# A change to a kernel

A Trainium2 kernel in raw Bass. Each change is traced through the code before it is run; then its result is given, and at the end why.

## The inputs

From the reference program:

~~~python
kernel_name = 'mk_gnn_resnorm_d4_gnn_r32_20a787'
~~~

The reference program's inputs, by name, type and shape:

~~~text
x: float32 [6250, 64]
src: int32 [100000]
dst: int32 [100000]
edge_attr_32: float32 [100000, 32]
edge_type_2: int32 [100000]
L0_gnn_relation_emb: float32 [2, 64]
L0_gnn_att_w: float32 [128, 1]
L0_gnn_att_b: float32 [1]
L0_gnn_W_w: float32 [64, 64]
L0_gnn_W_b: float32 [64]
L1_gnn_W_std: float32 [64, 64]
L1_gnn_a_src_std: float32 [64]
L1_gnn_a_dst_std: float32 [64]
L1_gnn_b_std: float32 [64]
L1_gnn_W_skip: float32 [128, 64]
L1_gnn_a_src_skip: float32 [64]
L1_gnn_a_dst_skip: float32 [64]
L1_gnn_b_skip: float32 [64]
L2_gnn_Wq: float32 [64, 64]
L2_gnn_bq: float32 [64]
L2_gnn_Wk: float32 [64, 64]
L2_gnn_bk: float32 [64]
L2_gnn_Wf: float32 [64, 64]
L2_gnn_bf: float32 [64]
L3_gnn_Wq: float32 [3, 64, 64]
L3_gnn_Wk: float32 [3, 64, 64]
L3_gnn_Wv: float32 [3, 64, 64]
L3_gnn_Wo: float32 [3, 64, 64]
L3_gnn_We: float32 [3, 32, 4]
L3_gnn_Wem: float32 [3, 160, 32]
L3_gnn_bem: float32 [3, 32]
L3_gnn_gn: float32 [3, 64]
L3_gnn_bn: float32 [3, 64]
L3_gnn_ge: float32 [3, 32]
L3_gnn_be: float32 [3, 32]
~~~

## The kernel

This version passes the check below. Parts that the changes do not touch are left out, as marked.

~~~python
from contextlib import ExitStack, contextmanager
import math
import numpy as np
import concourse.bass as bass
from concourse import mybir
F32 = mybir.dt.float32
I32 = mybir.dt.int32
BF16 = mybir.dt.bfloat16
ALU = mybir.AluOpType
ACT = mybir.ActivationFunctionType
AX = mybir.AxisListType
P = 128
N, E, D, DE, NH = 6250, 100000, 64, 32, 4
C = -(-N // P)
NP = P * C
K = 28
CHUNKS = 28
KT = K * CHUNKS
EP = P * KT
LOOPS = CHUNKS // 2
BIG = 1.0e30
REP = 4
# ... lines 23 to 35 left out
class Signals(dict):
    def __init__(self, nc, ctx, prefix, names, pairs):
        self.all = []
        for n in names.split():
            self[n] = ctx.enter_context(nc.semaphore(prefix + n))
            self.all.append(self[n])
        for n in pairs.split():
# ... lines 43 to 67 left out
class Phase:
# ... lines 69 to 76 left out
    def shared(self, name, first, then):
        piece = self.sbuf(name, [P, max(words(first), words(then))])
        return views(piece, first), views(piece, then)
# ... lines 80 to 84 left out
def phase(nc):
    with ExitStack() as ctx:
# ... lines 87 to 89 left out
        with nc.Block(no_gpsimd_drain=True) as block:
            @block.gpsimd
            def _(gp):
                gp.dma_reset()
                for first, last in runs(h.num for h in s.sems):
                    gp.sem_clear(range(first, last + 1))
# ... lines 96 to 105 left out
def bc(ap, n):
    return ap.unsqueeze(len(ap.shape)).to_broadcast([*ap.shape, n])
def mid(ap, n):
    return ap.unsqueeze(1).to_broadcast([ap.shape[0], n, ap.shape[1]])
# ... lines 110 to 119 left out
def start(nc, g, a):
    with phase(nc) as ph:
# ... lines 122 to 124 left out
        later.update(pairs)
        later["b_rows"] = ph.sbuf("b_rows", [P, 2, K, D])[:]
        banks = ph.psum("banks", [P, 8, 512])[:]
        ph.now = ph.block(drained=False)
        ready = prepare(nc, g, a, ph, banks, work, halves, later["b_rows"])
        layer0_edges(nc, g, a, ph, banks, later, ready)
def prepare(nc, g, a, ph, banks, tiles, halves, b_rows):
    s = ph.signals("dst_loaded loaded hist_done dve_link pool_link pe_done zeros_set zeroed b_zeroed acc_zeroed ready "
                   "first_rows firsts_ready", "onehot_ready onehot_used", prefix="start_")
    dst_i, lo_i, src_i, typ_i, kpos = (tiles[n].bitcast(I32) for n in "dst_i lo_i src_i typ_i kpos".split())
    dst_f, lo_f, hi_f, work = (tiles[n] for n in "dst_f lo_f hi_f work".split())
    lo_i, src_i, typ_i, kpos = (x[:, 0:KT] for x in (lo_i, src_i, typ_i, kpos))
    lo_f, hi_f, work = (x[:, 0:KT] for x in (lo_f, hi_f, work))
    lo_hot, hi_hot, iota_w = (halves[n].bitcast(BF16) for n in "lo_hot hi_hot iota_w".split())
# ... lines 139 to 152 left out
    set_i = ph.sbuf("set_i", [P, CHUNKS, PICKED], I32)
    set_f = ph.sbuf("set_f", [P, CHUNKS, PICKED])
    gat_wT = ph.sbuf("gat_wT", [D, D + 2 * D])
    gat_a = ph.sbuf("gat_a", [D, 4])
    ps_hist, ps_cum, ps_tot, ps_w = (banks[:, i] for i in range(2, 6))
# ... lines 158 to 172 left out
    def _(act):
        act.wait_ge(s["zeros_set"], 1)
        act.dma_start(g.d_b64[0:EP, :].rearrange("(p k) w -> p (k w)", p=P).rearrange("p (r x) -> p r x", x=1568),
                      mid(zeros[:], KT * D // 1568)).then_inc(s["b_zeroed"], 16)
        for r in range(REP):
            act.dma_start(g.d_acc[r][0:2 * NP, :].rearrange("(p k) w -> p (k w)", p=P)
                          .rearrange("p (r x) -> p r x", x=1568),
                          mid(zeros[:], 2 * C * D // 1568)).then_inc(s["acc_zeroed"], 16)
# ... lines 181 to 195 left out
    def _(gp):
# ... lines 197 to 202 left out
        for k in range(K):
            gp.indirect_dma_start(b_rows[:, 0, k, :], None, g.d_x[:, :],
                                  offset(dst_i[:, 1 + k:2 + k])).then_inc(s["first_rows"], 16)
        gp.wait_ge(s["first_rows"], 16 * K)
    @block.vector
    def _(v):
        link = Link(v, s["dve_link"])
# ... lines 210 to 215 left out
        link(nc.vector.tensor_copy(iota_w[:], bc(g.iota[:], K)))
# ... lines 217 to 224 left out
        with v.Fori(0, LOOPS) as t:
            for b in range(2):
                cols = bass.ds((2 * t + b) * K, K)
                v.wait_ge(s["onehot_used"][b], t + 1)
                nc.vector.tensor_tensor(lo_hot[:, b], iota_w[:], mid(lo_b[:, cols], P), ALU.is_equal)
                nc.vector.tensor_tensor(hi_hot[:, b], iota_w[:, 0:C, :], mid(hi_b[:, cols], C),
# ... lines 231 to 235 left out
        link(nc.vector.tensor_scalar(g.ident[:], g.iota[:], g.pcol[:, 0:1], None, ALU.is_equal))
# ... lines 237 to 268 left out
        link(nc.vector.memset(g.in_set[:], 0.0))
        link(nc.vector.memset(g.set_row[:], 0.0))
        columns = hi_f.rearrange("p (c k) -> p c k", k=K)[:, :, K - PICKED:]
        link(nc.vector.tensor_scalar(set_i[:], columns, 37.0 / P, None, ALU.mult))
        link(nc.vector.tensor_scalar(set_i[:], set_i[:], 8, None, ALU.logical_shift_right))
        link(nc.vector.tensor_scalar(set_f[:], set_i[:], float(SET), None, ALU.mult))
        link(nc.vector.scalar_tensor_tensor(g.in_set[:, 0:CHUNKS, :], columns, 1.0 / P, set_f[:],
                                            ALU.mult, ALU.subtract))
        link(nc.vector.tensor_tensor(g.set_row[:, 0:CHUNKS, :], set_f[:],
                                     lo_f.rearrange("p (c k) -> p c k", k=K)[:, :, K - PICKED:], ALU.add))
# ... lines 279 to 284 left out
        link(nc.vector.tensor_reduce(bnd[:, 0:1], work[:], AX.X, ALU.min))
# ... lines 286 to 292 left out
        link(nc.vector.tensor_reduce(bnd[:, 4:5], g.same[:, 0:KT], AX.X, ALU.min))
# ... lines 294 to 296 left out
        link(nc.vector.tensor_copy(g.gat_w[:, 0, D:D + 2], ps_w[:, 0:2]))
        link(nc.vector.tensor_copy(g.gat_w[0:D, 1, D:D + 2], ps_w[0:D, 2:4]))
    @block.tensor
    def _(pe):
        for b in range(2):
            pe.sem_inc(s["onehot_used"][b], 1)
        pe.wait_ge(s["dve_link"], 1)
        nc.tensor.matmul(ps_hist[:, 0:C], zero_hot[:], zero_hot[:, 0:C], start=True, stop=False)
        with pe.Fori(0, LOOPS) as t:
            for b in range(2):
                pe.wait_ge(s["onehot_ready"][b], t + 1)
                for k in range(K):
                    mm = nc.tensor.matmul(ps_hist[:, 0:C], lo_hot[:, b, :, k], hi_hot[:, b, :, k],
                                          start=False, stop=False)
                mm.then_inc(s["onehot_used"][b], 1)
# ... lines 312 to 318 left out
        nc.tensor.matmul(ps_tot[0:68, 128:256], bnd[:, 5:6].to_broadcast([P, 68]), g.ident[:],
                         start=True, stop=True)
        nc.tensor.matmul(ps_w[:, 0:2], gat_wT[:, 0:2 * D], gat_a[:, 0:2], start=True, stop=True)
        nc.tensor.matmul(ps_w[0:D, 2:4], gat_wT[:, 2 * D:], gat_a[:, 2:4],
                         start=True, stop=True).then_inc(s["pe_done"], 1)
    return s
def layer0_edges(nc, g, a, ph, banks, tiles, ready):
    BANK = 8
    SG = [(k, min(k + BANK, K)) for k in range(0, K, BANK)]
    KG = [(k, k + 4) for k in range(0, K, 4)]
    SG_BANKS = len(SG)
    SPREAD = [(f, f + MASK_ROWS) for f in range(0, D, MASK_ROWS)]
    s = ph.signals("pool_steps spread_link dve_link keys_f keys_turned pairs_ready  sums_copied "
                   "zeros_set b_turned x_spread seed_taken loaded shifted exp_done",
                   "b_loaded spread_done added0 added1 added2 added3 idx_ready pairs_used")
    b_rows, pairs, earlier, sums = (tiles[n] for n in "b_rows pairs earlier sums".split())
    b_f = ph.sbuf("b_f", [P, 2, D, K])
    key_f = ph.sbuf("key_f", [P, 2, K])
# ... lines 337 to 347 left out
    ps_key, ps_sum, ps_same = (banks[:, 0], banks[:, 1]), banks[:, 2:2 + SG_BANKS], (banks[:, 6], banks[:, 7])
# ... lines 349 to 363 left out
    def _(v):
        nc.vector.memset(ps_same[0][:, 0:MASK_ROWS * K], 0.0)
        nc.vector.memset(mask_rows(ps_same[1])[:, :, 0:1], 0.0).then_inc(s["zeros_set"], 1)
# ... lines 367 to 370 left out
        pre(nc.vector.tensor_tensor(prod[:], g.x[:], mid(relw[:, 0], C), ALU.mult))
        pre(nc.vector.tensor_reduce(dot[:], prod[:], AX.X, ALU.add))
        for ty in range(2):
            pre(nc.vector.tensor_tensor(rel_prod[:], relw[:, 2 + ty], relw[:, 1], ALU.mult))
            pre(nc.vector.tensor_reduce(rel[:, ty:ty + 1], rel_prod[:], AX.X, ALU.add))
# ... lines 376 to 381 left out
        v.sem_inc(s["seed_taken"], 1)
        with v.Fori(0, LOOPS) as t:
            for b in range(2):
# ... lines 385 to 388 left out
                nc.vector.tensor_copy(key_f[:, b], g.key[:, cols]).then_inc(s["keys_f"], 1)
                v.wait_ge(s["keys_f"], chunk + 1)
                for i, (k0, k1) in enumerate(KG):
                    v.wait_ge(s["keys_turned"], len(KG) * chunk + i + 1)
                    pr = nc.vector.tensor_tensor(
                        pairs[:, b, k0:k1, :], ps_key[i % 2][:].rearrange("p (k e) -> p k e", e=P),
                        bc(key_f[:, b, k0:k1], P), ALU.is_equal)
                    pr.then_inc(s["pairs_ready"], 1)
                v.wait_ge(s["b_turned"], chunk + 2)
                first = b_f[:, b, :, 0]
                link(nc.vector.scalar_tensor_tensor(first, g.seed[:, 0:D], g.same[:, bass.ds(chunk * K, 1)], first,
                                                    ALU.mult, ALU.add))
                for f0, f1 in SPREAD:
                    part = flat(b_f[:, b, f0:f1, :])
                    last = nc.vector.tensor_tensor_scan(part, ps_same[b][:, 0:MASK_ROWS * K], part, 0.0,
# ... lines 404 to 408 left out
                v.wait_ge(s["pairs_ready"], len(KG) * (chunk + 1))
                for k0, k1 in KG:
                    last = nc.vector.tensor_tensor(earlier[:, k0:k1, :], pairs[:, b, k0:k1, :],
                                                   mid(g.after[:], k1 - k0), ALU.mult)
                link(last)
                link(nc.vector.tensor_reduce(again[:], earlier[:], AX.X, ALU.max))
                link(nc.vector.tensor_scalar(idx_f[:], key_f[:, b], spare[:, 0:1], -1.0, ALU.subtract, ALU.mult))
                link(nc.vector.tensor_tensor(idx_f[:], idx_f[:], again[:], ALU.mult))
                link(nc.vector.tensor_tensor(idx_f[:], idx_f[:], key_f[:, b], ALU.add))
# ... lines 418 to 422 left out
    def _(pe):
        for b in range(2):
            pe.sem_inc(s["pairs_used"][b], 1)
        with pe.Fori(0, LOOPS) as t:
            for b in range(2):
                chunk = 2 * t + b
                pe.wait_ge(s["keys_f"], chunk + 1)
                for i, (k0, k1) in enumerate(KG):
                    if i >= 2:
                        pe.wait_ge(s["pairs_ready"], len(KG) * chunk + i - 1)
                    for k in range(k0, k1):
                        mm = nc.tensor.matmul(ps_key[i % 2][:, (k - k0) * P:(k - k0 + 1) * P],
                                              key_f[:, b, k:k + 1].to_broadcast([P, P]), g.ident[:],
                                              start=True, stop=True)
                    mm.then_inc(s["keys_turned"], 1)
                pe.wait_ge(s["pairs_ready"], len(KG) * (chunk + 1))
                pe.wait_ge(s["spread_done"][b], t + 1)
                pe.wait_ge(s["sums_copied"], chunk + 1)
                for i, (k0, k1) in enumerate(SG):
                    for k in range(k0, k1):
                        mm = nc.tensor.matmul(ps_sum[:, i, (k - k0) * D:(k - k0 + 1) * D],
                                              pairs[:, b, k, :], b_f[:, b, :, k], start=True, stop=True)
                mm.then_inc(s["pairs_used"][b], 1)
    @block.scalar
    def _(act):
        act.sem_inc(s["sums_copied"], 1)
        act.sem_inc(s["b_turned"], 1)
        def turn_b(chunk, b, loads):
            nc.scalar.copy(mask_rows(ps_same[b])[:, :, 1:], mid(g.same[:, bass.ds(chunk * K + 1, K - 1)], MASK_ROWS))
# ... lines 452 to 456 left out
        act.wait_ge(ready["first_rows"], 16 * K)
# ... lines 458 to 470 left out
    def _(gp):
# ... lines 472 to 481 left out
        with gp.Fori(0, LOOPS) as t:
            for b in range(2):
                chunk = 2 * t + b
                gp.wait_ge(s["idx_ready"][b], t + 1)
                gp.wait_ge(s["sums_copied"], chunk + 2)
                for k in range(K):
                    r = k % REP
                    if k >= REP:
                        gp.wait_ge(added[b][r], 16 * (PER * t + k // REP + 1))
                    else:
                        gp.wait_ge(added[1 - b][r], 16 * (PER * (t + b) + 1))
                    gp.sem_inc(s["pool_steps"], 1)
                    gp.indirect_dma_start(g.d_acc[r][:, :], offset(idx[:, b, k:k + 1]), sums[:, b, k, :], None,
                                          compute_op=ALU.add).then_inc(added[b][r], 16)
        for r in range(REP):
            for b in range(2):
                gp.wait_ge(added[b][r], 16 * (PER * LOOPS + 1))
        gp.wait_ge(s["x_spread"], 16 * C)
# ... lines 500 to 506 stand in the diff
assert SETS * SET == C
def edge_tiles(kind, update=False, clear=None, **_):
    X = COLS.get(kind, 0)
    H = NH if kind == "multi" else 1
    R = D + 2 * H
    TW = {"gat": D + 2, "dot": 2 * D, "multi": 2 * D + DE if update else 2 * D}[kind]
    BW = {"gat": 1, "dot": D, "multi": D + DE if update else D}[kind]
    EW = DE if kind == "multi" else 1
    tiles = dict(b_rows=[P, K, BW], b_f=[P, 2, BW, K], values=[P, 2, R, K], state=[P, 2, K, R],
                 prod=[P, K, D if kind != "gat" else 1], e_rows=[P, 2, K, EW],
# ... lines 517 to 523 stand in the diff
    FZ = D + H
    R = FZ + H
    table = {"gat": g.d_t66, "dot": g.d_t128, "multi": g.d_t160 if update else g.d_t128}[kind]
    TW = table.shape[1]
    v0 = TW - D if kind != "gat" else 0
    k0 = TW - 2 * D
    spread = {"gat": g.d_b1, "dot": g.d_b64, "multi": g.d_b96 if update else g.d_b64}[kind]
    BW = spread.shape[1]
    seed0 = D + 1 if kind == "gat" else 0
    states = g.d_e72 if kind == "multi" else g.d_e66
    multi = kind == "multi"
    EW = DE if multi else 1
    G4 = K // 4
    HALVES = ((0, 4), (4, G4))
    turns = 2 if update else 1
    MR = min(BW, MASK_ROWS)
    PARTS = BW // MR
    PW = MR
    HF = D // H
    if multi:
# ... lines 544 to 551 stand in the diff
    s = ph.signals("pool_steps sp_steps we_read state_init dve_link logits_done exps_done loaded e_turned e_copied "
                   "e_product we_product pre_ready gelu_done centred squared var_ready rooted tail_saved "
                   "b_loaded b_turned spread_done mask_ready factors_wide states_done states_turned zeros_set "
                   "split_hi split_rest split_mid split_done keys keys_turned hot_made cols_done cols_taken",
                   "idx_ready e_loaded gathered rows_used stored e_ready e_stored", "edge_")
    rows = rows["rows"]
    b_rows, b_f, values, state, prod, e_rows, e_T, pre, sq, zeros = (
        tiles[n] for n in "b_rows b_f values state prod e_rows e_T pre sq zeros".split())
    idx = ph.sbuf("idx", [P, 2, K], I32)
    given = ph.sbuf("given", [P, FZ])
    maxima = ph.sbuf("maxima", [P, H, K + 1])
    logits = ph.sbuf("logits", [P, H, K])
    factors = ph.sbuf("factors", [P, 2, H, K])
    first_f = ph.sbuf("first_f", [P, H])
    stat = ph.sbuf("stat", [P, 2, K])
    w_em = ph.sbuf("w_em", [P, P if update else 1])
    w_e = ph.sbuf("w_e", [P, 16])
    gs = ph.sbuf("gs", [P, 2, DE])
    prime = ph.sbuf("prime", [1, 4])
    if X:
        key_f = ph.sbuf("key_f", [P, X])
        member = ph.sbuf("member", [P, X, SET])
# ... lines 574 to 583 stand in the diff
    keep = flat(ps_keep)[:, 0:(H * FR if multi else FR) * K].rearrange("p (f k) -> p f k", k=K)
    def e_columns(b, q):
        return e_rows[:, b, 4 * q:4 * q + 4, :].rearrange("p k f -> p (k f)")
    block = ph.now
    def pairs(eng, body):
        with eng.Fori(0, LOOPS - 1 if X else LOOPS) as t:
            for b in range(2):
                body(t, b, True)
        if X:
            for b in range(2):
                body(LOOPS - 1, b, False)
    @block.sync
    def _(sp):
        if multi:
            sp.dma_start(w_e[:], a["w_e"]).then_inc(s["loaded"], 16)
            if update:
                sp.dma_start(w_em[:], a["w_em"]).then_inc(s["loaded"], 16)
# ... lines 601 to 608 left out
        with sp.Fori(0, LOOPS) as t:
            for b in range(2):
                chunk = 2 * t + b
                cols = bass.ds(chunk * K, K)
                if multi:
                    if update:
                        sp.wait_ge(s["e_stored"][b], 16 * (t + 1))
                    sp.sem_inc(s["sp_steps"], 1)
# ... lines 617 to 627 left out
        if update:
# ... lines 629 to 631 left out
    def _(gp):
        def gather(t, b, columns):
            gp.wait_ge(s["rows_used"][b], t + 1)
            gp.wait_ge(s["idx_ready"][b], t + 1)
            gp.sem_inc(s["pool_steps"], 1)
            for k in range(columns):
                gp.indirect_dma_start(rows[:, b, k, :], None, table[:, :],
                                      offset(idx[:, b, k:k + 1])).then_inc(s["gathered"][b], 16)
        if X:
            gather(0, 0, K)
            gather(0, 1, KG)
        with gp.Fori(1 if X else 0, LOOPS) as t:
            for b in range(2):
                gather(t, b, KG)
        gp.wait_ge(ready["spread_done"], 16 * C)
        gp.wait_ge(ready["seeded"], 16)
        gp.wait_ge(s["gathered"][0], 16 * (KG * LOOPS + X))
        gp.wait_ge(s["gathered"][1], 16 * KG * LOOPS)
    @block.scalar
    def _(act):
# ... lines 652 to 655 left out
        def widen_mask(start):
            nc.scalar.copy(same_w[:, :, 1:], mid(g.same[:, bass.ds(start + 1, K - 1)], MR)).then_inc(s["mask_ready"], 1)
# ... lines 658 to 660 left out
        for b in range(2):
            act.dma_start(prime[0:1, b:b + 1], g.d_x[0:1, 0:1]).then_inc(s["stored"][b], 16)
            if update:
                act.dma_start(prime[0:1, 2 + b:3 + b], g.d_x[0:1, 0:1]).then_inc(s["e_stored"][b], 16)
        if X:
            act.wait_ge(ready["result_copied"], ready["copied"])
            for c0, c1 in GROUPS:
                nc.scalar.copy(split[:, 0, c0:c1, :], g.proj[:, c0:c1, 0:TW]).then_inc(s["split_hi"], 1)
            for j, (c0, c1) in enumerate(GROUPS):
                act.wait_ge(s["split_rest"], j + 1)
                nc.scalar.copy(split[:, 1, c0:c1, :], rest[:, c0:c1, :]).then_inc(s["split_mid"], 1)
# ... lines 672 to 675 left out
        if update:
            turn_e(0)
        def one(t, b, more):
# ... lines 679 to 682 left out
            if multi and not update:
                turn_e(chunk)
            if update:
# ... lines 686 to 698 left out
            nc.scalar.activation(first_f[:], factors[:, 0, :, 0], ACT.Exp).then_inc(s["exps_done"], 1)
            for h in range(H):
                wide = nc.scalar.activation(keep[:, h * FR:(h + 1) * FR, 1:], mid(factors[:, 0, h, 1:], FR), ACT.Exp)
            wide.then_inc(s["factors_wide"], 1)
            if update:
                turn_e(2 * chunk + 2)
            act.wait_ge(s["spread_done"], (PARTS + 1) * (chunk + 1) + 1)
            turn_b(chunk + 2, b)
            act.wait_ge(s["stored"][b], 16 * (t + 1))
            act.wait_ge(s["states_done"], chunk + 1)
            nc.scalar.copy(state[:, b], values[:, b].rearrange("p f k -> p k f")).then_inc(s["states_turned"], 1)
            act.wait_ge(s["states_turned"], chunk + 3)
            act.dma_start(edge_rows(states)[:, cols, :], state[:, b]).then_inc(s["stored"][b], 16)
        pairs(act, one)
        for b in range(2):
            act.wait_ge(s["stored"][b], 16 * (LOOPS + 1))
            if update:
# ... lines 716 to 743 stand in the diff
        def turn(n, b):
            for half, (q0, q1) in enumerate(HALVES):
                if half:
                    pe.wait_ge(s["e_copied"], 2 * n + 1)
                for q in range(q0, q1):
                    mm = nc.tensor.transpose(ps_eT[:, (q - q0) * P:(q - q0 + 1) * P],
                                             e_columns(b, q), g.ident[:])
                mm.then_inc(s["e_turned"], 1)
        def old_product(chunk, b, round_, again=True):
            pe.wait_ge(s["e_loaded"][b], 16 * (round_ + 1))
            turn(2 * chunk, b)
            if again:
                pe.wait_ge(s["pre_ready"], chunk)
            for q in range(G4):
                if q % 4 == 0:
                    pe.wait_ge(s["e_copied"], 4 * chunk + q // 4 + 1)
                mm = nc.tensor.matmul(ps_em[:, q // 4, (q % 4) * P:(q % 4 + 1) * P], e_T[:, q, :],
                                      w_em[:], start=True, stop=True)
            mm.then_inc(s["e_product"], 1)
        if update:
            old_product(0, 0, 0, False)
        with pe.Fori(0, LOOPS) as t:
            for b in range(2):
                chunk = 2 * t + b
                if update:
# ... lines 769 to 771 left out
                else:
                    pe.wait_ge(s["e_loaded"][b], 16 * (t + 1))
                    turn(chunk, b)
                pe.wait_ge(s["we_read"], chunk + 1)
                for q in range(G4):
                    if q % 4 == 0:
                        pe.wait_ge(s["e_copied"], 2 * (turns * chunk + turns - 1) + q // 4 + 1)
                    mm = nc.tensor.matmul(ps_we[:, q * 16:(q + 1) * 16], e_T[:, q, :], w_e[:],
                                          start=True, stop=True)
                mm.then_inc(s["we_product"], 1)
                if update:
                    old_product(chunk + 1, 1 - b, t + b)
    LINKS = {"gat": 6, "dot": 7, "multi": 13 if update else 6}[kind] + (2 if X else 0)
    @block.vector
    def _(v):
        for b in range(2):
            nc.vector.tensor_copy(idx[:, b], g.src[:, b * K:b * K + K]).then_inc(s["idx_ready"][b], 1)
# ... lines 789 to 796 stand in the diff
                nc.vector.tensor_tensor(rest[:, c0:c1, :], g.proj[:, c0:c1, 0:TW], split[:, 0, c0:c1, :],
                                        ALU.subtract).then_inc(s["split_rest"], 1)
            for j, (c0, c1) in enumerate(GROUPS):
                v.wait_ge(s["split_mid"], j + 1)
                nc.vector.tensor_tensor(split[:, 2, c0:c1, :], rest[:, c0:c1, :], split[:, 1, c0:c1, :],
                                        ALU.subtract).then_inc(s["split_done"], 1)
        v.wait_ge(ready["spread_done"], 16 * C)
        v.wait_ge(ready["seeded"], 16)
        if clear is not None:
            nc.vector.memset(zeros[:], 0.0).then_inc(s["zeros_set"], 1)
        nc.vector.memset(maxima[:], -BIG)
        nc.vector.memset(values[:, 1], 0.0)
        nc.vector.memset(keep[:, :, 0:1], 0.0)
        if multi:
            nc.vector.memset(keep_z[:, :, 0:1], 0.0)
        nc.vector.memset(same_w[:, :, 0:1], 0.0).then_inc(s["state_init"], 1)
        for b in range(2):
            v.sem_inc(s["states_turned"], 1)
        v.sem_inc(s["we_read"], 1)
        v.wait_ge(s["state_init"], 1)
        if update:
            v.wait_ge(s["loaded"], 48)
        def spread_part(chunk, b, start, i, before):
            if i == 0:
                v.wait_ge(s["b_turned"], chunk + 1)
                first = b_f[:, b, :, 0]
                nc.vector.scalar_tensor_tensor(first, before, g.same[:, bass.ds(start, 1)], first,
                                               ALU.mult, ALU.add).then_inc(s["spread_done"], 1)
                v.wait_ge(s["spread_done"], (PARTS + 1) * chunk + 1)
                v.wait_ge(s["mask_ready"], chunk + 1)
# ... lines 827 to 841 stand in the diff
            G, B, V = rows[:, b], b_f[:, b].rearrange("p f k -> p k f"), values[:, b]
            cut_c = g.cut[:, bass.ds(chunk * K, K)]
            def spread_next(i):
# ... lines 845 to 855 stand in the diff
                    last = nc.vector.tensor_tensor(pre[:, q0:q1], G[:, q0:q1, 0:DE], B[:, q0:q1, D:D + DE], ALU.add)
                link(last)
                v.wait_ge(s["e_product"], chunk + 1)
                nc.vector.tensor_tensor(flat(pre[:]), flat(pre[:]),
                                        ps_em.rearrange("p a x -> p (a x)")[:, 0:K * DE],
                                        ALU.add).then_inc(s["pre_ready"], 1)
                for i in range(3):
                    spread_next(i)
                v.wait_ge(s["gelu_done"], chunk + 1)
                link(nc.vector.tensor_tensor(pre[:], pre[:], e, ALU.add))
                link(nc.vector.tensor_reduce(stat[:, 0], pre[:], AX.X, ALU.add))
                nc.vector.scalar_tensor_tensor(pre[:], bc(stat[:, 0], DE), -1.0 / DE, pre[:],
                                               ALU.mult, ALU.add).then_inc(s["centred"], 1)
                for i in range(3, PARTS - 1):
                    spread_next(i)
                v.wait_ge(s["squared"], chunk + 1)
                link(nc.vector.tensor_reduce(stat[:, 1], sq[:], AX.X, ALU.add))
                nc.vector.tensor_scalar(stat[:, 1], stat[:, 1], 1.0 / DE, 1e-5, ALU.mult, ALU.add).then_inc(s["var_ready"], 1)
                v.wait_ge(s["centred"], chunk + 1)
                link(nc.vector.tensor_tensor(pre[:], pre[:], mid(gs[:, 0], K), ALU.mult))
                v.wait_ge(s["rooted"], chunk + 1)
                link(nc.vector.reciprocal(stat[:, 1], stat[:, 1]))
                link(nc.vector.tensor_tensor(pre[:], pre[:], bc(stat[:, 1], DE), ALU.mult))
                nc.vector.tensor_tensor(e, pre[:], mid(gs[:, 1], K), ALU.add).then_inc(s["e_ready"][b], 1)
            if kind == "gat":
# ... lines 881 to 883 left out
            else:
# ... lines 885 to 887 left out
                link(nc.vector.tensor_reduce(logits[:].rearrange("p h k -> p k h"),
                                             prod[:].rearrange("p k (h d) -> p k h d", h=H), AX.X, ALU.add))
# ... lines 890 to 892 left out
            if multi:
                v.wait_ge(s["we_product"], chunk + 1)
                nc.vector.scalar_tensor_tensor(
                    logits[:], logits[:], 0.25, ps_we[:, 0:K * NH].rearrange("p (k h) -> p h k", h=NH),
                    ALU.mult, ALU.add).then_inc(s["we_read"], 1)
                v.wait_ge(s["we_read"], chunk + 2)
            for h in range(H):
                last = nc.vector.tensor_tensor_scan(maxima[:, h, 1:], cut_c, logits[:, h], maxima[:, h, 0:1],
                                                    ALU.add, ALU.max)
            link(last)
            nc.vector.tensor_tensor(factors[:, 1], logits[:], maxima[:, :, 1:], ALU.subtract)
            link(nc.vector.tensor_tensor(factors[:, 0], maxima[:, :, 0:K], mid(cut_c, H), ALU.add))
            nc.vector.tensor_tensor(factors[:, 0], factors[:, 0], maxima[:, :, 1:], ALU.subtract).then_inc(s["logits_done"], 1)
            if kind != "gat":
                for i in range(PARTS - 1 if update else 0, PARTS):
                    spread_next(i)
            v.wait_ge(s["logits_done"], chunk + 1)
# ... lines 910 to 916 stand in the diff
                                    weights.unsqueeze(2).to_broadcast([P, H, HF, K]),
                                    ALU.mult).then_inc(s["rows_used"][b], 1)
            before = values[:, 1 - b, 0:FZ, K - 1]
            nc.vector.tensor_tensor(given[:, 0:D].rearrange("p (h d) -> p h d", h=H),
                                    before[:, 0:D].rearrange("p (h d) -> p h d", h=H),
                                    bc(first_f[:], HF), ALU.mult)
            link(nc.vector.tensor_tensor(given[:, D:FZ], before[:, D:FZ], first_f[:], ALU.mult))
            v.wait_ge(s["rows_used"][b], t + 2)
            link(nc.vector.tensor_tensor(V[:, 0:FZ, 0], V[:, 0:FZ, 0], given[:], ALU.add))
            v.wait_ge(s["factors_wide"], chunk + 1)
            if multi:
                nc.vector.tensor_tensor_scan(flat(V[:, D:FZ, :]), flat(keep_z), flat(V[:, D:FZ, :]), 0.0,
                                             ALU.mult, ALU.add)
            for f0, f1, m in SCANS:
                last = nc.vector.tensor_tensor_scan(flat(V[:, f0:f1, :]), flat(keep[:, m:m + f1 - f0, :]),
                                                    flat(V[:, f0:f1, :]), 0.0, ALU.mult, ALU.add)
            last.then_inc(s["states_done"], 1)
            v.wait_ge(s["states_done"], chunk + 1)
# ... lines 935 to 947 stand in the diff
        v.wait_ge(s["tail_saved"], 1)
PART_BUFS = 4
TURNS = ((0, 4), (4, GC))
assert C == NG * GC and GC <= 8
def node_tiles(kind, width=D, extra=False, w_o=None, out_w=0, out=None, **_):
    R = D + 2 * (NH if kind == "multi" else 1)
    summing = kind == "sum"
    tiles = dict(agg=[P, C, D], part=[P, PART_BUFS if summing else 1, 2, REP, GC * D if summing else 1],
                 st=[P, C, 1 if summing else R], own=[P, GC, D], tmp=[P, GC, D])
    if out is None and out_w:
        tiles["out"] = [P, C, out_w]
    turned = dict(agg_T=[D + 1 if summing else D, 2 if w_o is not None else 1, GC, P],
                  rows_T=[width + (1 if extra else 0), 2, GC, P])
    return turned, tiles
def nodes(nc, g, ph, banks, turned, tiles, kind, rows=None, bias=None, gelu=False, renew=False, w_o=None, h_norm=None, copy=None,
          store=None,
          width=D, weights=None, from_sbuf=False, extra=False, out_w=0, out=None, tables=(),
          spread=None, seed=None):
    H = NH if kind == "multi" else 1
    FZ = D + H
    R = FZ + H
    states = g.d_e72 if kind == "multi" else g.d_e66
    gat, multi, summing = kind == "gat", kind == "multi", kind == "sum"
    norm = renew or not gat
# ... lines 972 to 983 left out
    place = {o: i for i, o in enumerate(order)}
# ... lines 985 to 995 left out
    agg, part, st, own, tmp = (tiles[n] for n in "agg part st own tmp".split())
    wide = ph.sbuf("wide", [P, FZ])
    mx = ph.sbuf("mx", [FZ, P + 1])
    sm = ph.sbuf("sm", [FZ, P + 1])
    fac = ph.sbuf("fac", [FZ, 2, P])
    edge_state = ph.sbuf("edge_state", [P, R])
    given = ph.sbuf("given", [P, 2, FZ])
    fac2 = ph.sbuf("fac2", [P, 2, FZ])
    both = ph.sbuf("both", [P, FZ])
# ... lines 1005 to 1013 left out
    if out is None and out_w:
        out = tiles["out"]
    ps_tails, ps_turn, ps_mix, ps_out = banks[:, 0], (banks[:, 1], banks[:, 2]), banks[:, 3], banks[:, 4:4 + NB]
    ps_t, ps_b = ps_tails[:, 0:2 * P], ps_tails[:, 2 * P:2 * P + 2 * FZ]
    fresh = rows[:, :, width - D:width] if gat and not renew else agg
    block = ph.now
    def widen(v, link, src, out):
        nc.vector.tensor_copy(out[:, 0:D].rearrange("p (h d) -> p h d", h=H), bc(src, D // H))
        link(nc.vector.tensor_copy(out[:, D:FZ], src))
# ... lines 1023 to 1055 left out
    def _(v):
        link = Link(v, s["dve_link"])
        def join():
            widen(v, link, g.tail[:, FZ:R], wide)
# ... lines 1060 to 1062 left out
            link(nc.vector.tensor_tensor_scan(mx[:, 1:], g.pass_cut[0:FZ, :], ps_t[0:FZ, P:2 * P], mx[:, 0:1],
                                              ALU.add, ALU.max))
            nc.vector.tensor_tensor(fac[:, 1], ps_t[0:FZ, P:2 * P], mx[:, 1:], ALU.subtract)
            link(nc.vector.tensor_tensor(fac[:, 0], mx[:, 0:P], g.pass_cut[0:FZ, :], ALU.add))
            nc.vector.tensor_tensor(fac[:, 0], fac[:, 0], mx[:, 1:], ALU.subtract).then_inc(s["scanned"], 1)
            v.wait_ge(s["tails_exp"], 1)
            link(nc.vector.tensor_tensor(fac[:, 1], fac[:, 1], ps_t[0:FZ, 0:P], ALU.mult))
# ... lines 1070 to 1073 left out
            widen(v, link, edge_state[:, FZ:R], wide)
# ... lines 1075 to 1078 left out
            nc.vector.tensor_tensor(fac2[:, 0], fac2[:, 0], edge_state[:, 0:FZ], ALU.mult)
            link(nc.vector.tensor_tensor(fac2[:, 1], fac2[:, 1], given[:, 0], ALU.mult))
            nc.vector.tensor_tensor(merged[:, 0:FZ], fac2[:, 0], fac2[:, 1], ALU.add)
            nc.vector.tensor_copy(merged[:, FZ:R], both[:, D:FZ]).then_inc(s["scanned"], 1)
# ... lines 1083 to 1086 left out
        if width > D:
            link(nc.vector.tensor_copy(rows[:, :, 0:D], g.x[:]))
        if loads:
            v.wait_ge(s["loaded"], 16 * len(loads))
        def finish(j):
            cols = slice(*groups[j])
            v.wait_ge(s[f"collected{j}"], 16 * (PARTS if summing else GC))
            if summing:
# ... lines 1095 to 1097 left out
                for ty in range(2):
                    by_node = sums[:, ty, 0].rearrange("p (c f) -> p c f", f=D)
                    last = nc.vector.tensor_tensor(by_node, by_node, bc(g.attention[:, ty, cols], D), ALU.mult)
# ... lines 1101 to 1104 left out
            if not gat:
# ... lines 1106 to 1109 left out
                for h in range(H):
                    w = D // H
                    last = nc.vector.tensor_tensor(agg[:, cols, h * w:(h + 1) * w],
                                                   st[:, cols, h * w:(h + 1) * w], bc(rec[:, :, h], w), ALU.mult)
# ... lines 1114 to 1125 left out
            link(nc.vector.tensor_tensor(share[:], share[:], mid(ls[:, 2], 2), ALU.mult))
            nc.vector.tensor_tensor(own[:], h[:, cols, 0:D], bc(share[:, 1], D), ALU.mult)
            link(nc.vector.tensor_tensor(tmp[:], st[:, cols, 0:D], bc(share[:, 0], D), ALU.mult))
            link(nc.vector.tensor_tensor(own[:], own[:], tmp[:], ALU.add))
            nc.vector.tensor_tensor(fresh[:, cols, :], own[:], mid(bias_sb[:], GC), ALU.add).then_inc(s["summed"], 1)
        def normalise(j, n=0):
# ... lines 1132 to 1146 left out
            link(nc.vector.tensor_reduce(stat[:, 0], target, AX.X, ALU.add))
            link(nc.vector.scalar_tensor_tensor(target, bc(stat[:, 0], D), -1.0 / D, target, ALU.mult, ALU.add))
            link(nc.vector.tensor_tensor(tmp[:], target, target, ALU.mult))
            link(nc.vector.tensor_reduce(stat[:, 1], tmp[:], AX.X, ALU.add))
# ... lines 1151 to 1153 left out
            last = nc.vector.tensor_tensor(target, target, bc(stat[:, 1], D), ALU.mult)
            if multi and n == 0:
                link(last)
                link(nc.vector.tensor_tensor(target, target, mid(gs[:, 0], GC), ALU.mult))
                last = nc.vector.tensor_tensor(target, target, mid(gs[:, 1], GC), ALU.add)
# ... lines 1159 to 1171 left out
    def turned_rows(step, j):
        return (agg, agg_T, D) if step == "mix" else (rows, rows_T, width)
    @block.scalar
    def _(act):
# ... lines 1176 to 1180 left out
        def functions(j):
            cols = slice(*groups[j])
            if gat:
# ... lines 1184 to 1191 left out
        def copy_turned(step, j):
# ... lines 1193 to 1195 left out
            for i, (k0, k1) in enumerate(TURNS):
                act.wait_ge(s["turned"], 2 * place[step, j] + i + 1)
# ... lines 1198 to 1217 left out
    def _(pe):
        if not summing:
            pe.wait_ge(s["dve_link"], 1)
            nc.tensor.transpose(ps_t[0:FZ, 0:P], g.tail[:, 0:FZ], g.ident[:])
            nc.tensor.transpose(ps_t[0:FZ, P:2 * P], wide[:], g.ident[:]).then_inc(s["turned_tails"], 1)
            pe.wait_ge(s["scanned"], 2)
            nc.tensor.transpose(ps_b[:, 0:FZ], sm[:, 0:P], g.ident[0:FZ, 0:FZ])
            nc.tensor.transpose(ps_b[:, FZ:2 * FZ], mx[:, 0:P], g.ident[0:FZ, 0:FZ]).then_inc(s["back_turned"], 1)
# ... lines 1226 to 1229 left out
        for p, (step, j) in enumerate(order):
# ... lines 1231 to 1233 left out
            for i, (k0, k1) in enumerate(TURNS):
                if p:
                    pe.wait_ge(s["turn_copied"], 2 * p - 1 + i)
                for k in range(k0, k1):
                    mm = nc.tensor.transpose(ps_turn[i][0:w, (k - k0) * P:(k - k0 + 1) * P],
                                             src[:, j * GC + k, :], g.ident[:])
                mm.then_inc(s["turned"], 1)
            pe.wait_ge(s["turn_copied"], 2 * p + 2)
            if step == "mix":
# ... lines 1243 to 1246 left out
                for k in range(GC):
                    mm = nc.tensor.matmul(ps_mix[:, k * D:(k + 1) * D], agg_T[:, j % 2, k, :], w_o_sb[:],
                                          start=True, stop=True)
                mm.then_inc(s["mixed"], 1)
            else:
                for n, (k0, k1) in enumerate(pieces):
                    if j:
                        pe.wait_ge(s["result_copied"], NB * (j - 1) + n + 1)
                    for k in range(k0, k1):
                        mm = nc.tensor.matmul(ps_out[:, n, (k - k0) * out_w:(k - k0 + 1) * out_w],
                                              rows_T[:, j % 2, k, :], weights if from_sbuf else w_sb[:],
                                              start=True, stop=True)
                    mm.then_inc(s["multiplied"], 1)
# ... lines 1260 to 1284 left out
def layer(nc, g, node, edge=None):
    with phase(nc) as ph:
        turned, rows = ph.shared("turned", *[f for f, _ in (node_tiles(**node), edge_tiles(**edge) if edge else ({}, {}))])
        wide, chunk = ph.shared("wide", *[f for _, f in (node_tiles(**node), edge_tiles(**edge) if edge else ({}, {}))])
        banks = ph.psum("banks", [P, 8, 512])[:]
        ph.now = ph.block()
        ready = nodes(nc, g, ph, banks, turned, wide, **node)
        if edge:
            edges(nc, g, ph, banks, rows, chunk, ready, **edge)
class Graph:
    pass
def build(nc, a, out):
    g = Graph()
    with ExitStack() as ctx:
        def sb(name, shape, dt=F32):
            return ctx.enter_context(nc.sbuf_tensor(name, shape, dt))
        def dram(name, shape, dt=F32):
            return nc.dram_tensor(name, shape, dt, kind="Internal").ap()
        g.x, g.h = sb("x", [P, C, D]), sb("h", [P, C, D])
        g.ident, g.ones, g.iota = sb("ident", [P, P]), sb("ones", [P, P]), sb("iota", [P, P])
        g.before, g.after = sb("before", [P, P]), sb("after", [P, P])
        g.pcol = sb("pcol", [P, 1])
        g.row = sb("row", [P, C])
# ... lines 1308 to 1314 stand in the diff
        g.idx_first, g.idx_last = sb("idx_first", [P, C], I32), sb("idx_last", [P, C], I32)
        g.seed, g.tail = sb("seed", [P, 96]), sb("tail", [P, 72])
        g.gat_w = sb("gat_w", [P, 2, D + 2])
        g.d_x = a["x_pad"]
        g.d_acc = [dram(f"d_acc{r}", [ACC_ROWS, D]) for r in range(REP)]
        g.d_b1, g.d_b64, g.d_b96 = (dram(f"d_b{w}", [B_ROWS, w]) for w in (1, 64, 96))
        g.d_e66, g.d_e72 = (dram(f"d_e{w}", [E_ROWS, w]) for w in (66, 72))
        g.d_t66, g.d_t128, g.d_t160 = (dram(f"d_t{w}", [NP, w]) for w in (66, 128, 160))
        g.d_q64, g.d_q96 = dram("d_q64", [NP, 64]), dram("d_q96", [NP, 96])
        g.d_edge = dram("d_edge", [EP, DE])
        start(nc, g, a)
        def w_edges(i):
            return {k: a[k][i] for k in ("w_e", "w_em", "e_norm")}
        with scratch(nc, "proj", [P, C, D + 2]) as proj:
            g.proj = proj
            gat = dict(out=proj, out_w=D + 2, from_sbuf=True, tables=[(g.d_t66, 0, D + 2)],
                       spread=(g.d_b1, D + 1, D + 2), seed=(g.d_t66, D + 2))
            std = dict(gat, weights=g.gat_w[0:D, 1, :])
            layer(nc, g, dict(kind="sum", rows=g.x, w_o=a["l0_w"], **std), dict(kind="gat"))
            with nc.Fori(0, 3):
                layer(nc, g, dict(kind="gat", rows=g.h, bias=a["b_std"], gelu=True, **std), dict(kind="gat"))
            with scratch(nc, "stacked", [P, C, 2 * D]) as stacked:
                layer(nc, g, dict(kind="gat", rows=stacked, bias=a["b_std"], gelu=True, width=2 * D,
                                  **dict(gat, weights=g.gat_w[:, 0, :])), dict(kind="gat", clear=g.d_b96))
            layer(nc, g, dict(kind="gat", rows=g.x, bias=a["b_skip"], renew=True, weights=a["l2_w"], extra=True,
                              out_w=3 * D, tables=[(g.d_t128, 0, 2 * D), (g.d_q64, 2 * D, 3 * D)],
                              spread=(g.d_b64, 2 * D, 3 * D), seed=(g.d_q64, D)), dict(kind="dot", a=a))
        layer(nc, g, dict(kind="dot", rows=g.x, copy=g.h, weights=a["l3_w0"], extra=True, out_w=192,
                          tables=[(g.d_t128, 0, 128), (g.d_q64, 128, 192)], spread=(g.d_b64, 128, 192),
                          seed=(g.d_q64, D)), dict(kind="multi", a=w_edges(0)))
        with nc.Fori(0, 2) as i:
            layer(nc, g, dict(kind="multi", rows=g.h, w_o=a["w_o"][i], h_norm=a["h_norm"][i], weights=a["l3_w"][i + 1],
                              extra=True, out_w=256, tables=[(g.d_t160, 0, 160), (g.d_q96, 160, 256)],
                              spread=(g.d_b96, 160, 256), seed=(g.d_q96, 96)),
                  dict(kind="multi", a=w_edges(i + 1), update=True))
        layer(nc, g, dict(kind="multi", w_o=a["w_o"][2], h_norm=a["h_norm"][2], store=out))
# ... lines 1351 to 1412 left out
~~~

## The check

Each version is built for the chip and then run in the instruction-level simulator with its race detector on. The run must end, and the outputs must be finite and agree with the reference within bounds. A version can fail by a data race, a semaphore race, a deadlock, NaN or inf, wrong values, a read of memory that it has not written, or a refusal by the build. The simulator fills memory that was never written with NaN and refuses most reads of bytes that still belong to an earlier tile.

## Change 1, to the kernel above

~~~diff
--- before.py
+++ after.py
@@ -500,7 +500,7 @@
 NG = 7
 GC = C // NG
 GROUPS = [(j * GC, (j + 1) * GC) for j in range(NG)]
-COLS = {"gat": 4}
+COLS = {"gat": 5}
 PICKED = max(COLS.values())
 SETS = 7
 SET = C // SETS
@@ -517,7 +517,7 @@
                  e_T=[P, K // 4 if kind == "multi" else 1, P], pre=[P, K, EW], sq=[P, K, EW],
                  zeros=[P, K if clear is not None else 1, 96])
     if X:
-        tiles.update(hot=[P, X, SETS, P // 2], split=[P, 3, C, TW // 2], found=[P, X, SET, TW])
+        tiles.update(hot=[P, 2, X, SETS, P // 2], split=[P, 3, C, TW // 2], found=[P, X, SET, TW])
     return dict(rows=[P, 2, K, TW]), tiles
 def edges(nc, g, ph, banks, rows, tiles, ready, kind, a=None, update=False, clear=None):
     H = NH if kind == "multi" else 1
@@ -544,8 +544,8 @@
         FR = HF // 2
         SCANS = [(h * HF + f, h * HF + f + FR, h * FR) for h in range(H) for f in range(0, HF, FR)]
     else:
-        FR = FZ // 2 + 1
-        SCANS = [(0, FR, 0), (FR, FZ, 0)]
+        FR = FZ // 5 if kind == "gat" else FZ // 2 + 1
+        SCANS = [(f, min(f + FR, FZ), 0) for f in range(0, FZ, FR)]
     LINES = [(k, k + K // 4) for k in range(0, K, K // 4)]
     X = COLS.get(kind, 0)
     KG = K - X
@@ -574,10 +574,12 @@
         hot, split, found = tiles["hot"].bitcast(BF16), tiles["split"].bitcast(BF16), tiles["found"]
         first_rows = g.row.rearrange("p (s c) -> p s c", c=SET)[:, :, 0]
         rest = flat(tiles["state"].rearrange("p b k r -> p (b k) r"))[:, 0:C * TW].rearrange("p (c w) -> p c w", w=TW)
-        ps_key = banks[:, 0, 0:X * P].rearrange("p (x e) -> p x e", e=P)
-        ps_col = banks[:, 1:1 + X, 0:SET * TW]
+        ps_keys = [banks[:, 0 if i < 4 else 6, i % 4 * P:(i % 4 + 1) * P] for i in range(X)]
+        ps_cols = [banks[:, 1 + i, 0:SET * TW] for i in range(X)]
     ps_eT, ps_em, ps_we, ps_same, ps_w, ps_keep = (
-        banks[:, 0], banks[:, 1:3], banks[:, 3], banks[:, 5, 256:] if X else banks[:, 4], banks[:, 5], banks[:, 6:8])
+        banks[:, 0], banks[:, 1:3], banks[:, 3], banks[:, 4], banks[:, 5], banks[:, 6:8])
+    if X:
+        ps_same, ps_w, ps_keep = banks[:, 7, FR * K:], banks[:, 7, (FR + 1) * K:], banks[:, 7:8]
     same_w = ps_same[:, 0:MR * K].rearrange("p (f k) -> p f k", k=K)
     weights = ps_w[:, 0:H * K].rearrange("p (h k) -> p h k", k=K)
     keep_z = ps_w[:, H * K:2 * H * K].rearrange("p (h k) -> p h k", k=K)
@@ -716,28 +718,34 @@
                 act.wait_ge(s["e_stored"][b], 16 * (LOOPS + 1))
     @block.tensor
     def _(pe):
-        def columns(n):
+        def turn_keys(n, first=False):
             pe.wait_ge(s["keys"], n)
-            pe.wait_ge(s["hot_made"], X * (n - 1) + 1)
+            if not first:
+                pe.wait_ge(s["hot_made"], X * (n - 1))
             for i in range(X):
-                mm = nc.tensor.matmul(ps_key[:, i, :], key_f[:, i:i + 1].to_broadcast([P, P]), g.ident[:],
+                mm = nc.tensor.matmul(ps_keys[i], key_f[:, i:i + 1].to_broadcast([P, P]), g.ident[:],
                                       start=True, stop=True)
             mm.then_inc(s["keys_turned"], 1)
-            pe.wait_ge(s["cols_taken"], n)
+        def columns(n, place, first=False):
             for i in range(X):
-                pe.wait_ge(s["hot_made"], X * (n - 1) + i + 2)
+                if not first:
+                    pe.wait_ge(s["cols_taken"], X * (n - 2) + i + 1)
+                pe.wait_ge(s["hot_made"], X * (n - 1) + i + 1)
                 for j in range(SETS):
                     for part in range(3):
-                        mm = nc.tensor.matmul(ps_col[:, i, :], hot[:, i, j, :],
+                        mm = nc.tensor.matmul(ps_cols[i], hot[:, place, i, j, :],
                                               flat(split[:, part, j * SET:(j + 1) * SET, :]),
                                               start=j == 0 and part == 0, stop=j == SETS - 1 and part == 2)
                 mm.then_inc(s["cols_done"], 1)
         if X:
             pe.wait_ge(s["split_done"], len(GROUPS))
-            columns(1)
+            turn_keys(1, True)
+            turn_keys(2)
+            columns(1, 1, True)
             with pe.Fori(0, LOOPS - 1) as t:
                 for b in range(2):
-                    columns(2 * t + b + 2)
+                    turn_keys(2 * t + b + 3)
+                    columns(2 * t + b + 2, b)
         if not multi:
             return
         pe.wait_ge(s["loaded"], 16 * (3 if update else 1))
@@ -789,8 +797,6 @@
         for b in range(2):
             v.sem_inc(s["rows_used"][b], 1)
         if X:
-            v.sem_inc(s["cols_taken"], 1)
-            v.sem_inc(s["hot_made"], 1)
             nc.vector.tensor_copy(key_f[:], g.set_row[:, 1, :]).then_inc(s["keys"], 1)
             for j, (c0, c1) in enumerate(GROUPS):
                 v.wait_ge(s["split_hi"], j + 1)
@@ -827,15 +833,17 @@
             part = flat(b_f[:, b, i * PW:(i + 1) * PW, :])
             mask = ps_same[:, 0:PW * K]
             nc.vector.tensor_tensor_scan(part, mask, part, 0.0, ALU.mult, ALU.add).then_inc(s["spread_done"], 1)
-        def one_hots(n):
+        def one_hots(n, place):
             v.wait_ge(s["keys_turned"], n)
             for i in range(X):
-                nc.vector.tensor_tensor(hot[:, i], mid(ps_key[:, i, :], SETS), bc(first_rows, P),
+                nc.vector.tensor_tensor(hot[:, place, i], mid(ps_keys[i], SETS), bc(first_rows, P),
                                         ALU.is_equal).then_inc(s["hot_made"], 1)
         for i in range(PARTS):
             spread_part(0, 0, 0, i, g.seed[:, seed0:seed0 + BW])
         if X:
-            one_hots(1)
+            one_hots(1, 1)
+            nc.vector.tensor_copy(key_f[:], g.set_row[:, 2, :]).then_inc(s["keys"], 1)
+            one_hots(2, 0)
         def one(t, b, more):
             chunk = 2 * t + b
             link = Link(v, s["dve_link"], chunk * LINKS)
@@ -845,11 +853,10 @@
                 spread_part(chunk + 1, 1 - b, (chunk + 1) * K, i, b_f[:, b, :, K - 1])
             v.wait_ge(s["spread_done"], (PARTS + 1) * (chunk + 1))
             v.wait_ge(s["gathered"][b], 16 * (KG * (t + 1) + (X if b == 0 else 0)))
-            if X:
-                v.wait_ge(s["cols_taken"], chunk + 1)
             nc.vector.tensor_copy(idx[:, b], g.src[:, bass.ds((chunk + 2) * K, K)]).then_inc(s["idx_ready"][b], 1)
             if X and more:
-                nc.vector.tensor_copy(key_f[:], g.set_row[:, chunk + 2, :]).then_inc(s["keys"], 1)
+                v.wait_ge(s["keys_turned"], chunk + 2)
+                nc.vector.tensor_copy(key_f[:], g.set_row[:, chunk + 3, :]).then_inc(s["keys"], 1)
             if update:
                 e = e_rows[:, b]
                 for q0, q1 in LINES:
@@ -910,7 +917,7 @@
             v.wait_ge(s["states_turned"], chunk + 1)
             nc.vector.tensor_copy(V[:, FZ:R, :], maxima[:, :, 1:])
             nc.vector.tensor_copy(maxima[:, :, 0:1], maxima[:, :, K:K + 1])
-            v.wait_ge(s["exps_done"], chunk + 1)
+            v.wait_ge(s["factors_wide" if X else "exps_done"], chunk + 1)
             nc.vector.tensor_copy(V[:, D:FZ, :], weights)
             nc.vector.tensor_tensor(V[:, 0:D, :].rearrange("p (h d) k -> p h d k", h=H),
                                     G[:, :, v0:v0 + D].rearrange("p k (h d) -> p h d k", h=H),
@@ -935,13 +942,15 @@
             if X and (more or b == 0):
                 link(nc.vector.tensor_tensor(member[:], mid(g.iota[:, 0:SET], X), bc(g.in_set[:, chunk + 1, :], SET),
                                              ALU.is_equal))
-                v.wait_ge(s["cols_done"], X * (chunk + 1))
-                link(nc.vector.tensor_tensor(found[:], ps_col.rearrange("p x (c w) -> p x c w", w=TW), bc(member[:], TW),
-                                             ALU.mult))
-                nc.vector.tensor_reduce(rows[:, 1 - b, KG:K, :], found.rearrange("p x c w -> p x w c"), AX.X,
-                                        ALU.add).then_inc(s["cols_taken"], 1)
+                for i in range(X):
+                    v.wait_ge(s["cols_done"], X * chunk + i + 1)
+                    nc.vector.tensor_tensor(found[:, i], ps_cols[i].rearrange("p (c w) -> p c w", w=TW),
+                                            bc(member[:, i], TW), ALU.mult).then_inc(s["cols_taken"], 1)
+                v.wait_ge(s["cols_taken"], X * (chunk + 1))
+                link(nc.vector.tensor_reduce(rows[:, 1 - b, KG:K, :], found.rearrange("p x c w -> p x w c"), AX.X,
+                                             ALU.add))
             if X and more:
-                one_hots(chunk + 2)
+                one_hots(chunk + 3, 1 - b)
             assert link.n == LINKS or not more, (kind, update, link.n)
         pairs(v, one)
         nc.vector.tensor_copy(g.tail[:, 0:R], values[:, 1, :, K - 1]).then_inc(s["tail_saved"], 1)
@@ -1308,7 +1317,7 @@
         g.same, g.cut = sb("same", [P, KT + 2 * K]), sb("cut", [P, KT])
         g.src = sb("src", [P, KT + 2 * K], I32)
         g.key = sb("key", [P, KT])
-        g.in_set, g.set_row = sb("in_set", [P, CHUNKS + 2, PICKED]), sb("set_row", [P, CHUNKS + 2, PICKED])
+        g.in_set, g.set_row = sb("in_set", [P, CHUNKS + 3, PICKED]), sb("set_row", [P, CHUNKS + 3, PICKED])
         g.attention = sb("attention", [P, 2, C])
         g.pass_cut = sb("pass_cut", [68, P])
         g.dst0, g.idx_join = sb("dst0", [P, 1], I32), sb("idx_join", [P, 1], I32)
~~~

### Trace

1. Hunks in order.
 - `COLS` 4→5: PICKED=5, X=5, KG=23 for "gat".
 - `hot` gains a place dimension: [P,2,5,7,64]. `found` follows X.
 - `FR`/`SCANS`: for gat FZ=65, so FR=13 and there are five scans.
 - PSUM map: keys in bank 0 and bank 6, columns in banks 1–5; mask, weights and keep go to bank 7.
 - PE: `columns` is split into `turn_keys` and `columns`; semaphores keys, hot_made, keys_turned, cols_taken, cols_done.
 - DVE prologue: two `sem_inc`s removed, `one_hots(1, 1)`, a second key copy and `one_hots(2, 0)` added.
 - DVE `one`: the cols_taken wait is removed, a keys_turned wait is added, and set_row index is chunk+3.
 - exps_done wait becomes factors_wide for X.
 - Taking of columns is per bank; the reduce gets a `link`.
 - `in_set`, `set_row`: 31 rows.

2. Shapes and other kinds. C=49, SETS=SET=7, TW=66, H=1, R=66. The scans are (0,13),(13,26),(26,39),(39,52),(52,65), all reading `keep[:, 0:13]`, whose column 0 is memset to 0, so each row restarts. For "dot", FR=33 gives (0,33),(33,65), as before. "multi" keeps its own branch. `columns` in the start phase is `K - PICKED:`, the last five, which are exactly `KG:K`. Closed.

3. Bank 7 extents. keep takes 13*28=364 columns, 0–363. `ps_same` starts at 364 and uses MR*K=28 (BW=1), to 391. `ps_w` starts at 392 and uses 28, to 419. `keep_z` is a view to 447 and is unused for gat. All are inside 512. Column tiles are 7*66=462 ≤ 512, one bank each. Keys 0–3 fill bank 0 and key 4 takes columns 0–127 of bank 6. No overlap.

4. Could ACT and DVE now collide in bank 7? The Trainium skill on PSUM says two engines in one bank and quadrant collide even at different columns. ACT writes there are `widen_mask`, the weights exp and the keep exp. DVE accesses are the init memsets, the spread scan, the weight reads and the keep scans.
 - Weight reads against the keep exp: this was legal when they lay in banks 5 and 6–7. Now DVE waits `factors_wide`, which is on the last keep write. Closed.
 - Keep scans against the next chunk's `widen_mask`: ACT waits `states_done >= chunk+1` before its state copy, at the end of `one`, so later ACT writes come after the scans.
 - Spread scan against the exp: the gat `spread_next` call is in a left-out line. The visible later one is under `if kind != "gat"`, so gat's must precede logits_done. The old map already put mask and weights in bank 5, so that pair is an old one, and keep is written after the weights exp on the same FIFO engine.
 - Init: keep's memset precedes the mask memset that increments state_init on DVE. ACT's wait on it is left out; the mask has the same producer as before.

5. Is `first_f` still ready? Its Exp precedes the wide activation on ACT, a strict FIFO engine, and DVE waits `factors_wide`. Yes.

6. Prologue handshake. DVE sets keys=1 from row 1. PE `turn_keys(1, True)` writes banks 0 and 6, keys_turned=1. DVE `one_hots(1, 1)` makes hot_made=5, then overwrites key_f; PE has finished reading by keys_turned≥1. keys=2. PE `turn_keys(2)` waits keys≥2 and hot_made≥5, so DVE has left both key banks. keys_turned=2; `one_hots(2, 0)` gives hot_made=10. `columns(1, 1, True)` waits hot_made 1..5 and reads place 1. cols_done reaches 5. No cycle.

7. Trip chunk 0 (b=0). DVE: keys_turned≥2 holds, key_f←row 3, keys=3. PE: `turn_keys(3)` needs keys≥3 and hot_made≥10: holds. DVE then needs cols_done≥1..5 from `columns(1)`; cols_taken goes 1..5. PE `columns(2, 0)` waits cols_taken≥i+1 per bank and hot_made≥6..10. DVE `one_hots(3, 1)` waits keys_turned≥3 and writes place 1, whose reader `columns(1, 1)` is finished since cols_done≥5 was waited. Closed.

8. Middle trip, chunk 11 (b=1). keys=14 is set after keys_turned≥13. PE `turn_keys(14)` needs hot_made≥65, and 10+5*11=65. DVE takes cols_done≥56..60, from `columns(12)`. `one_hots(14, 0)` overwrites place 0, last read by `columns(12, 0)` of trip 10: done. `columns(13, 1)` uses place 1, made by `one_hots(13, 1)` in chunk 10. Places agree.

9. Last trips. PE runs chunks 0–25: `turn_keys` to 28, `columns` to 27. DVE's chunk 25 copies set_row 28, below 31 and zeroed by the memset; `one_hots(28)` is never used by a product. Chunk 26 (`more` False, b=0) waits cols_done up to 5*27=135, which exists. Chunk 27 takes nothing. in_set reaches row 27. No wait lacks an increment.

10. Does a PE write meet a DVE read on one bank? `columns(n)` enters column bank i only after that bank's `cols_taken`, attached to the reading tensor_tensor. Key banks are guarded by hot_made of the whole previous set. Accumulation uses one group per bank, `start` only at j=0, part 0. Keys in bank 0 are single start/stop products in disjoint columns, so bit clearing does no harm.

11. DVE reads after writes. The removed early `cols_taken` wait ordered the reduce into `rows` before the next chunk's reads; the reduce now carries `link`. `found` is read after `cols_taken >= X*(chunk+1)`. Links stay at two for X, member and reduce, so `LINKS` = 6+2 still matches the assertion. Each DVE instruction has at most one PSUM tensor input.

12. Nodes' banks in the same phase: tails 0, turn 1–2, mix 3, and ps_out bank 4 (7*66 columns, one piece). PE's new writes to 4, 5 and 6 follow `split_done`, which follows ACT's wait on `result_copied`. Closed.

13. Space. The gat layer with `clear` and `stacked` is the fullest gat layer. Edge tiles in words: 28+56+3696+3696+28+56+128+28+28+2688+4480+4851+2310 = 22073. Rows 3696, persistent about 14400 with proj, stacked 6272, small tiles about 1800: about 48200 words, 193 KB. The start phase grows by about half a KiB; its total cannot be formed. `rest` needs 49*66=3234 of state's 3696 words.

14. Gathers: `gathered[0]` ends at 16*(23*14+5), matching `gather(0, 0, K)` plus 13 rounds of 23. Consistent.

15. No fault was found. The riskiest access is DVE's read of `weights` in bank 7 beside ACT's keep writes, closed by `v.wait_ge(s["factors_wide" if X else "exps_done"], chunk + 1)`. The remaining doubt is the unseen placing of ACT's mask waits and the start phase's space. The forecast is a pass.

Verdict before the run: it passes the check (chance of passing: 86 in 100).

### Result

The version passed the check. It also gave the right result on a Trainium2 chip.

## Why change 1 passed

A near version failed with a data race:

~~~text
PsumBankConflict: PSUM bank conflict (core 0): DVE READ(banks_1545) and the earlier Activation WRITE(banks_1545) both use PSUM bank 7, partitions 0-31, and nothing orders them: the earlier instruction is Activation instruction #259 and engine DVE is only synchronized with Activation instructions through #258.
Prior Instruction I-2778 : ACT Activation out=[dt.float32@banks_1545_set+3585:[[4096, 128], [28, 13], [1, 27]]] in=[dt.float32@factors_2358_set+1:[[56, 128], [0, 13], [1, 27]], 0, 1, 0] func=ActivationFunctionType.Exp  update:S[edge_factors_wide]++1
[cut]
~~~

From that version to this one:

~~~diff
--- before.py
+++ after.py
@@ -854,8 +854,7 @@
             v.wait_ge(s["spread_done"], (PARTS + 1) * (chunk + 1))
             v.wait_ge(s["gathered"][b], 16 * (KG * (t + 1) + (X if b == 0 else 0)))
-            if X and (more or b == 0):
-                v.wait_ge(s["keys_turned"], chunk + 2)
             nc.vector.tensor_copy(idx[:, b], g.src[:, bass.ds((chunk + 2) * K, K)]).then_inc(s["idx_ready"][b], 1)
             if X and more:
+                v.wait_ge(s["keys_turned"], chunk + 2)
                 nc.vector.tensor_copy(key_f[:], g.set_row[:, chunk + 3, :]).then_inc(s["keys"], 1)
             if update:
@@ -919,5 +918,5 @@
             nc.vector.tensor_copy(V[:, FZ:R, :], maxima[:, :, 1:])
             nc.vector.tensor_copy(maxima[:, :, 0:1], maxima[:, :, K:K + 1])
-            v.wait_ge(s["exps_done"], chunk + 1)
+            v.wait_ge(s["factors_wide" if X else "exps_done"], chunk + 1)
             nc.vector.tensor_copy(V[:, D:FZ, :], weights)
             nc.vector.tensor_tensor(V[:, 0:D, :].rearrange("p (h d) k -> p h d k", h=H),
~~~

The easiest place to break is PSUM bank 7. The new map sets `ps_keep = banks[:, 7:8]` and `ps_w = banks[:, 7, (FR + 1) * K:]`. With FR=13, keep takes columns 0–363 and the weights 392–419. Before, they lay in banks 6–7 and bank 5. The columns are disjoint, but the Trainium skill's PSUM page says two engines in one bank and quadrant collide even at different addresses.

ScalarE writes keep after the activation that increments `exps_done`, so waiting on that semaphore leaves the keep write in flight while VectorE reads `weights`. The line that closes it is `v.wait_ge(s["factors_wide" if X else "exps_done"], chunk + 1)`, because `factors_wide` is attached to the keep activation.

The near version still had `v.wait_ge(s["exps_done"], chunk + 1)`. Its message names Activation #259, 13 rows of 27 columns starting at offset 3585 = 7*512+1, updating `edge_factors_wide`, with DVE synchronized only through #258. The DVE instruction is not named; likely it is `nc.vector.tensor_copy(V[:, D:FZ, :], weights)`.

The near diff also moves the `keys_turned` wait; nothing in the message ties the conflict to that. In the old layout, separate banks protected the shorter wait.

The trace in hindsight. The forecast was right. Step 4 decided it: it set the weight reads against the keep activation in bank 7 and closed the pair with `factors_wide`, which the near version waited on only later, before the keep scans. No step's conclusion is found false, but step 12 is loose in calling the PE writes to bank 4 new: the old `banks[:, 1:1 + X, 0:SET * TW]` with X=4 already reached bank 4, so only banks 5 and 6 are new. Steps 3, 8, 9, 13 and 14 recount correctly: 364, 65, 135, 22073 words, and 327 for `gathered[0]`.

Step 4 rested partly on left-out lines, among them where `widen_mask` is called, ACT's wait on `state_init` and the gat `spread_next` call. Step 13 could not total the start phase. The simulator pass settles both for the check, and the separate chip run gave the right result.

To carry over. When a remap puts PSUM regions that were in different banks into one bank, check for every access by one engine, read or write, that it is ordered after the last access by another engine anywhere in that bank and quadrant, not just in the columns it touches.
